# A change to a kernel

A Trainium2 kernel in raw Bass. Each change is traced through the code before it is run; then its result is given, and at the end why.

## The inputs

From the reference program:

~~~python
kernel_name = 'mk_recurrent_d1_jaxref_r4_6f8e87'
~~~

The reference program's inputs, by name, type and shape:

~~~text
L0_attn_x: float32 [4, 512, 512]
L0_attn_w_qkv: float32 [512, 1536]
L0_attn_w_out: float32 [512, 512]
L0_attn_q_gamma: float32 [32]
L0_attn_k_gamma: float32 [32]
L0_ffn_wq_gate: int32 [1408, 512]
L0_ffn_s_gate: float32 [1408]
L0_ffn_wq_up: int32 [1408, 512]
L0_ffn_s_up: float32 [1408]
L0_ffn_wq_down: int32 [512, 1408]
L0_ffn_s_down: float32 [512]
~~~

## The kernel

This version passes the check below. Parts that the changes do not touch are left out, as marked.

~~~python
from contextlib import ExitStack
import numpy as np
import concourse.bass as bass
from concourse import mybir
ALU = mybir.AluOpType
ACT = mybir.ActivationFunctionType
AX = mybir.AxisListType
F32 = mybir.dt.float32
F32R = mybir.dt.float32r
BF16 = mybir.dt.bfloat16
I32 = mybir.dt.int32
B, N, H = 4, 512, 512
NH = 16
HD = H // NH
P = 128
TB = N // P
KT = H // P
G = 4
HG = NH // G
GC = HG * HD
HID = 1408
MT = HID // P
LN_EPS, RMS_EPS, THETA, NEG, ZERO = 1e-5, 1e-6, 10000.0, -1e30, 128.0
SCALE = 1.0 / float(np.sqrt(HD))
VW = 2 * HD + 1
KS = 3 * HD
VR = 4
ST_OPS = [[(0, 0, 512)], [(1, 0, 384), (3, 384, 128)], [(2, 0, 256)]]
TURN = ()
SM_OPS = [[(0, 1, 2, 3)], [(0, 1), (2, 3)], [(0,), (1,), (2,), (3,)], [(0,), (1,), (2,), TURN, (3,)]]
SM_BASE = [sum(len(o) for o in SM_OPS[:t]) for t in range(TB)]
SM_UNIT = sum(len(o) for o in SM_OPS)
NOP = len(ST_OPS)
ST_W = [sum(o[2] for o in ops) for ops in ST_OPS]
ST_AT = [sum(ST_W[:e]) for e in range(NOP)]
UO = HG * NOP
def wait(eng, sem, value):
    if isinstance(value, int) and value <= 0:
        return
    eng.wait_ge(sem, value)
def wait_slot(eng, sem, n, pos, ring=2):
    value = n - pos if pos < ring - 1 else n - ring + 1
    if isinstance(value, int) and value <= 0:
        return
    eng.wait_ge(sem, value)
def build(nc, x, w_qkv, w_out, q_gamma, k_gamma, w_gate, s_gate, w_up, s_up, w_down, s_down,
          cos_tab, sin_tab, ident, ident_b, mask_s, mask_t, s_dram, rd_dram, xnt_dram, out):
    top = ExitStack()
    with top:
        def sem(name):
            return top.enter_context(nc.semaphore(name))
        def tiles(stack):
            def sb(name, shape, dt=F32):
                return stack.enter_context(nc.sbuf_tensor(name, shape, dt))
            return sb
        psum = [top.enter_context(nc.psum_tensor(f"bank{n}", [P, 512], F32)) for n in range(8)]
        QKV_PS, X_PS, W_PS, ST_PS, PV_PS = psum[0:2], psum[2:4], psum[4], psum[5:7], psum[7]
        GU_PS, DN_PS = psum[0:4], psum[4:8]
        pa = ExitStack()
        sb = tiles(pa)
# ... lines 61 to 63 left out
        wo_l = sb("wo_l", [P, KT, H], F32R)
        xnt_h = sb("xnt_h", [P, KT, N], F32R)
        xnt_l = sb("xnt_l", [P, KT, N], F32R)
        idf = sb("idf", [P, P])
        idr = sb("idr", [P, P], F32R)
        idb = sb("idb", [P, P], BF16)
        msk_s = sb("msk_s", [P, P], BF16)
        msk_t = sb("msk_t", [P, P], BF16)
        gam = sb("gam", [P, 2, HD])
        cg = sb("cg", [P, TB, 2, HD])
        sg = sb("sg", [P, TB, 2, HD])
        half = sb("half", [P, 8])
        xr = sb("xr", [P, TB, H])
        st6 = sb("st6", [P, 2, 8])
        mv = sb("mv", [P, 2, 8])
        ve = sb("ve", [P, 2, 8])
# ... lines 80 to 92 left out
        mx = sb("mx", [P, HG * TB])
        mrow0 = sb("mrow0", [TB, P], F32R)
        mrow = sb("mrow", [(HG - 1) * TB, P], F32R)
        den16 = sb("den16", [P, HG * TB])
        rd16 = sb("rd16", [P, HG * TB])
        with ExitStack() as early:
            stage = tiles(early)("stage", [P, KT, G * 3 * GC + H])
        pf = sb("pf", [P, sum(ST_W)])
        ph = sb("ph", [P, sum(ST_W)], F32R)
        pl = sb("pl", [P, sum(ST_W)], F32R)
        oraw = sb("oraw", [VW, HG, N])
        oh = sb("oh", [P, N])
        ol = sb("ol", [P, N])
        rdb = sb("rdb", [P, N])
        on_h = sb("on_h", [P, G, N], F32R)
        on_l = sb("on_l", [P, G, N], F32R)
        s_sb = sb("s_sb", [P, 2, H])
        pa.close()
        pbs = ExitStack()
        sb = tiles(pbs)
        wgu = sb("wgu", [P, MT, KT, 2 * P], F32R)
        wd = sb("wd", [P, MT, H], F32R)
        xb_h = sb("xb_h", [P, 2, KT, N], F32R)
        xb_l = sb("xb_l", [P, 2, KT, N], F32R)
        ht_h = sb("ht_h", [P, MT, N], F32R)
        ht_l = sb("ht_l", [P, MT, N], F32R)
        wst = sb("wst", [P, 2, KT * 2 * P], I32)
        sgu = sb("sgu", [P, 2, MT])
        sdb = sb("sdb", [P, H])
        gs = sb("gs", [P, 2, N])
        hf = sb("hf", [P, 2, N])
        yt = sb("yt", [P, 2, H])
        gt = sb("gt", [P, 2, H])
        xs = sb("xs", [P, 2, 2, H])
        res = sb("res", [P, 2, H])
        pbs.close()
        c_in = sem("c_in")
        w_in = [sem(f"w_in{g}") for g in range(G + 1)]
# ... lines 131 to 135 left out
        xs_out = sem("xs_out")
        qkv_full, sq_ok, vh_ok, ss_ok, rr_ok = (sem(n) for n in ("qkv_full", "sq_ok", "vh_ok", "ss_ok", "rr_ok"))
        qn_ok, vl_ok, rope_ok, qp_ok = (sem(n) for n in ("qn_ok", "vl_ok", "rope_ok", "qp_ok"))
        th_ok, tl_ok, tq_full, tk_full = (sem(n) for n in ("th_ok", "tl_ok", "tq_full", "tk_full"))
        tq_ev, tk_ev = sem("tq_ev"), sem("tk_ev")
        sm_full, sm_ok, mt_full, mt_ok, m_in = (sem(n) for n in ("sm_full", "sm_ok", "mt_full", "mt_ok", "m_in"))
        m0_in = sem("m0_in")
        st_full, p_ok, pl_ok, pv_ok, o_ev = (sem(n) for n in ("st_full", "p_ok", "pl_ok", "pv_ok", "o_ev"))
        og_in, d_in, rd_ok, rd_out, rb_in = (sem(n) for n in ("og_in", "d_in", "rd_ok", "rd_out", "rb_in"))
        os_ok, on_ok, onh_ok, onl_ok = (sem(n) for n in ("os_ok", "on_ok", "onh_ok", "onl_ok"))
        wo_full, s_ev = sem("wo_full"), sem("s_ev")
        s_out = [sem("s_out0"), sem("s_out1")]
        a_act, a_dve, a_pool = sem("a_act"), sem("a_dve"), sem("a_pool")
        ws_in = [sem("ws_in0"), sem("ws_in1")]
        wc_ok, wd_ok, c2_in = sem("wc_ok"), sem("wd_ok"), sem("c2_in")
        xb_in = [sem("xb_in0"), sem("xb_in1")]
        gu_full, gs_ok, hf_ok, hh_ok, hl_ok = (sem(n) for n in ("gu_full", "gs_ok", "hf_ok", "hh_ok", "hl_ok"))
        dn_full, y_ok, g_ok, sgx_ok, res_ok = (sem(n) for n in ("dn_full", "y_ok", "g_ok", "sgx_ok", "res_ok"))
        xs_in = [sem("xs_in0"), sem("xs_in1")]
        r_out = [sem("r_out0"), sem("r_out1")]
        block = top.enter_context(nc.Block())
        def run_beats(eng, beat):
            for c in range(-8, 8):
                beat(0, c)
            with eng.Fori(0, B - 1) as r:
                for c in range(8, 24):
                    beat(r, c)
            for c in range(8, 25):
                beat(B - 1, c)
        def there(index, count):
            return not isinstance(index, int) or 0 <= index < count
        SM_A, SM_B, SM_C = [(0,), (0,), (0,), (0, 1)], [(), (1,), (1,), (2, 3)], [(), (), (2, 3), (4,)]
        NB = B * G * TB
        def at(c, first):
            d, t = divmod(c - first, 16)
            return (d, t) if t < TB else (0, None)
        def sm_count(r, c):
            return SM_UNIT * 4 * r + SM_UNIT * (c // 4) + SM_BASE[c % 4]
# ... lines 174 to 179 left out
        def _(sp):
            load_x(sp, 0, 0)
            load_x(sp, 0, 1)
            sp.dma_start(idf[:], ident).then_inc(c_in, 16)
            sp.dma_start(stage[:, :, 0:3 * GC], w_qkv[:, :, 0:3 * GC]).then_inc(w_in[0], 16)
            load_x(sp, 0, 2)
            load_x(sp, 0, 3)
            for g in range(1, G):
                sp.dma_start(stage[:, :, g * 3 * GC:(g + 1) * 3 * GC],
                             w_qkv[:, :, g * 3 * GC:(g + 1) * 3 * GC]).then_inc(w_in[g], 16)
            sp.dma_start(stage[:, :, G * 3 * GC:], w_out).then_inc(w_in[G], 16)
            def gather(i, h):
                wait(sp, o_ev, 4 * i + h + 1)
                wait(sp, onl_ok, i)
                sp.dma_start(oh[HD * h:HD * h + HD, :], oraw[0:HD, h, :]).then_inc(og_in, 16)
                sp.dma_start(ol[HD * h:HD * h + HD, :], oraw[HD:2 * HD, h, :]).then_inc(og_in, 16)
            def den_out(i):
                wait(sp, rd_ok, i)
                sp.dma_start(den16[:], oraw[2 * HD:VW, :, :].rearrange("o h (a n) -> o (h a) n", n=HG * TB)
                             ).then_inc(d_in, 16)
            def den_in(i):
                wait(sp, rd_ok, i + 1)
                sp.dma_start(rd_dram[0:1, :].rearrange("o (p n) -> (o p) n", n=HG * TB),
                             rd16[:]).then_inc(rd_out, 16)
                wait(sp, rd_out, 16 * (i + 1))
                wait(sp, on_ok, i)
                sp.dma_start(rdb[:], rd_dram.rearrange("o (h n) -> (o h) n", h=HG).rearrange(
                    "h (o n) -> h o n", o=1).to_broadcast([HG, HD, N])).then_inc(rb_in, 16)
            def beat(r, c):
                if there(16 * r + c - 1, NB):
                    i, h = 4 * r + (c - 1) // 4, (c - 1) % 4
                    gather(i, h)
                    if h == HG - 1:
                        den_out(i)
                        den_in(i)
                d, t = at(c, 9)
                if t == TB - 1 and there(r + 1 + d, B):
                    nb = r + 1 + d
                    wait(sp, xt_hi, 4 * nb + 4)
                    wait(sp, xt_lo, 4 * nb + 4)
                    for n, t_ in ((0, xnt_h), (1, xnt_l)):
                        dst = xnt_dram[n, nb] if isinstance(nb, int) else \
                            xnt_dram[n, bass.ds(nb, 1)].rearrange("o p k n -> (o p) k n")
                        sp.dma_start(dst, t_[:].bitcast(F32)).then_inc(xs_out, 16)
            run_beats(sp, beat)
            sp.wait_ge(a_act, 1)
            sp.wait_ge(a_dve, 1)
            sp.wait_ge(a_pool, 1)
            sp.wait_ge(wo_full, 4 * B)
            sp.wait_ge(s_out[0], 16 * (2 * B + 1))
            sp.wait_ge(s_out[1], 16 * (2 * B + 1))
            sp.wait_ge(xs_out, 32 * B)
            def load_xb(b, par):
                for n, t in ((0, xb_h), (1, xb_l)):
                    src = xnt_dram[n, b] if isinstance(b, int) else \
                        xnt_dram[n, bass.ds(b, 1)].rearrange("o p k n -> (o p) k n")
                    sp.dma_start(t[:, par].bitcast(F32), src).then_inc(xb_in[par], 16)
            load_xb(0, 0)
            for m in range(MT):
                if m >= 2:
                    sp.wait_ge(wc_ok, m - 1)
                sp.dma_start(wst[:, m % 2, :], w_gate[m].rearrange("p k n -> p (k n)")).then_inc(ws_in[m % 2], 16)
                if m == 0:
                    sp.dma_start(sgu[:, 0, :], s_gate).then_inc(c2_in, 16)
                    sp.dma_start(sgu[:, 1, :], s_up).then_inc(c2_in, 16)
                    sp.dma_start(sdb[:], s_down.to_broadcast([P, H])).then_inc(c2_in, 16)
            for q in range(MT):
                n = MT + q
                sp.wait_ge(wc_ok, n - 1)
                sp.dma_start(wst[:, n % 2, 0:H], w_down[q]).then_inc(ws_in[n % 2], 16)
            def load_xs(b, t):
                n = 4 * b + t
                wait_slot(sp, res_ok, n, t)
                rows = slice(t * P, (t + 1) * P)
                for a, src in ((0, x), (1, s_dram)):
                    v = src[b, rows, :] if isinstance(b, int) else \
                        src[bass.ds(b, 1), rows, :].rearrange("o p d -> (o p) d")
                    sp.dma_start(xs[:, t % 2, a, :], v).then_inc(xs_in[t % 2], 16)
            def store(b, t):
                n = 4 * b + t
                wait(sp, res_ok, n + 1)
                v = out[bass.ds(b, 1), t * P:(t + 1) * P, :].rearrange("o p d -> (o p) d")
                sp.dma_start(v, res[:, t % 2, :]).then_inc(r_out[t % 2], 16)
            with sp.Fori(0, B // 2) as bb:
                for e in range(2):
                    b = 2 * bb + e
                    if e == 0:
                        wait(sp, gu_full, MT * (2 * bb))
                        load_xb(b + 1, 1)
                    else:
                        wait(sp, gu_full, MT * (2 * bb + 1))
                        load_xb(2, 0)
                    for t in range(TB):
                        load_xs(b, t)
                        if t >= 1:
                            store(b, t - 1)
                    store(b, TB - 1)
            for n in range(2):
                sp.wait_ge(r_out[n], 16 * 2 * B)
                sp.wait_ge(xb_in[n], 32 * (B // 2 + (n == 0)))
        @block.gpsimd
        def _(pool):
            pool.memset(kst[KS:KS + 1, :, :, :].bitcast(F32), 1.0).then_inc(ones_ok, 1)
            pool.wait_ge(ones_ok, 1)
            pool.memset(half[:], -0.5).then_inc(ones_ok, 1)
            pool.memset(sq[:, :, :, HD:HD + 1], HD * RMS_EPS).then_inc(ones_ok, 1)
            pool.memset(va[:, :, :, :, 2 * HD:VW].bitcast(F32), 1.0).then_inc(ones_ok, 1)
            pool.wait_ge(c_in, 16 * 8)
            for a in range(2):
                for t in range(TB):
                    pool.tensor_tensor(cg[:, t, a, :], ctab[:, t, :], gam[:, a, :], ALU.mult).then_inc(tab_ok, 1)
                    for lo, hi in ((0, HD // 2), (HD // 2, 0)):
                        pool.tensor_tensor(sg[:, t, a, lo:lo + HD // 2], stab[:, t, lo:lo + HD // 2],
                                           gam[:, a, hi:hi + HD // 2], ALU.mult).then_inc(tab_ok, 1)
            pool.wait_ge(tab_ok, 2 * TB * 3)
            def rstd_block(b, t):
                n = 4 * b + t
                wait(pool, ln_v, n + 1)
                pool.tensor_tensor(rstd[:, t % 2, 0:1], ve[:, t % 2, 0:1], half[:, 0:1], ALU.pow).then_inc(ln_r, 1)
            def inv_rms(n, s):
                wait(pool, ss_ok, n + 1)
                pool.tensor_tensor(rr[:, s, :], ss[:, s, :], half[:], ALU.pow).then_inc(rr_ok, 1)
            def rope(n, s, t):
                wait(pool, qn_ok, n + 1)
# ... lines 304 to 313 left out
                op.then_inc(rope_ok, 1)
            def out_sum(i):
                wait(pool, og_in, 16 * 2 * HG * (i + 1))
                pool.tensor_tensor(oh[:], oh[:], ol[:], ALU.add).then_inc(os_ok, 1)
            def norm(i):
                wait(pool, os_ok, i + 1)
                wait(pool, rb_in, 16 * (i + 1))
                pool.tensor_tensor(oh[:], oh[:], rdb[:], ALU.mult).then_inc(on_ok, 1)
            def beat(r, c):
                j, k = 16 * r + c, c % 4
                if there(j + 6, NB):
                    inv_rms(j + 6, (c + 6) % 2)
                if there(j + 6, NB):
                    rope(j + 6, (c + 6) % 2, (c + 6) % 4)
                d, t = at(c, 8)
                if t is not None and there(r + 1 + d, B):
                    rstd_block(r + 1 + d, t)
                if k == 1 and there(4 * r + (c - 5) // 4, B * G):
                    out_sum(4 * r + (c - 5) // 4)
                if k == 2 and there(4 * r + (c - 6) // 4, B * G):
                    norm(4 * r + (c - 6) // 4)
            run_beats(pool, beat)
            pool.sem_inc(a_pool, 1)
        @block.scalar
        def _(act):
            for dst, src in ((idb[:], ident_b), (msk_s[:], mask_s), (msk_t[:], mask_t), (ctab, cos_tab),
                             (stab, sin_tab), (gam[:, 0, :], q_gamma.to_broadcast([P, HD])),
                             (gam[:, 1, :], k_gamma.to_broadcast([P, HD]))):
                act.dma_start(dst, src).then_inc(c_in, 16)
            def split_w(g):
                act.wait_ge(w_in[g], 16)
                if g < G:
                    cols = slice(g * 3 * GC, (g + 1) * 3 * GC)
                    act.activation(wq_h[:, :, cols], stage[:, :, cols], ACT.Copy).then_inc(w_hi, 1)
                else:
                    act.activation(wo_h[:], stage[:, :, G * 3 * GC:], ACT.Copy).then_inc(w_hi, 1)
            def xt_high(b, t):
                n = 4 * b + t
                wait(act, xt_full, n + 1)
                if t == 0:
                    wait(act, xs_out, 32 * b)
                wait(act, qkv_full, 4 * (4 * b - 1) + t + 1)
                act.activation(xnt_h[:, :, t * P:(t + 1) * P], W_PS[:].rearrange("p (k n) -> p k n", k=KT),
                               ACT.Copy).then_inc(xt_hi, 1)
            def square(n, s, v, t):
                wait(act, qkv_full, n + 1)
                wait(act, ss_ok, n - 1)
                act.activation(sq[:, s, :, 0:HD], QKV_PS[s][:, 0:2 * GC].rearrange("p (h d) -> p h d", d=HD),
# ... lines 362 to 378 left out
            def k_evac(n, par, t):
                wait(act, tk_full, n + 1)
                act.activation(kst[0:KS, par, :, t * P:(t + 1) * P],
                               W_PS[0:KS, :].rearrange("p (h n) -> p h n", h=HG), ACT.Copy).then_inc(tk_ev, 1)
# ... lines 383 to 418 left out
            def s_store(b, t):
                wait(act, s_ev, 4 * b + t + 1)
                dst = s_dram[b, t * P:(t + 1) * P, :] if isinstance(b, int) else \
                    s_dram[bass.ds(b, 1), t * P:(t + 1) * P, :].rearrange("o p d -> (o p) d")
                act.dma_start(dst, s_sb[:, t % 2, :]).then_inc(s_out[t % 2], 16)
            def beat(r, c):
                j, k = 16 * r + c, c % 4
                attend, turned = there(j, NB), there(j + 5, NB)
                if c == 0 and isinstance(r, int) and r == 0:
                    act.wait_ge(w_lo, G + 1)
                d_s, t_s = at(c, 20)
                s_on = t_s is not None and there(r + d_s, B)
                def q_out():
                    if turned:
                        q_evac(j + 5, (c + 5) // 4 % 2, (c + 5) % 4)
                def o_out():
                    if there(j - 1, NB):
                        o_evac(j - 1, 4 * r + (c - 1) // 4, (c - 1) % 4)
                def xn_out():
                    d, t = at(c, 9)
                    if t is not None and there(r + 1 + d, B):
                        xt_high(r + 1 + d, t)
                if turned:
                    t_high(j + 5, (c + 5) % 2)
                if c == 8 and there(r + 1, B):
                    wait(act, xt_full, 4 * (r + 1))
                    for t in range(TB):
                        load_x(act, r + 1, t)
                if attend:
                    exps(j, c, 0)
                xn_out()
                if attend:
                    exps(j, c, 1)
                if s_on:
                    s_evac(r + d_s, t_s)
                if k == 3 and there(4 * r + (c - 7) // 4, B * G):
                    o_high(4 * r + (c - 7) // 4, (c - 7) // 4 % 4)
                q_out()
                if isinstance(r, int) and r == 0 and -6 <= c <= -3:
                    split_w(c + 7)
                o_out()
                if attend:
                    exps(j, c, 2)
                if k == 3 and there(j + 4, NB):
                    m0_out(r, c + 4, (c + 4) // 4 % 2)
                if k == 3 and there(j + 4, NB):
                    m_evac(4 * r + (c + 4) // 4, (c + 4) // 4 % 2)
                if turned:
                    k_evac(j + 5, (c + 5) // 4 % 2, (c + 5) % 4)
                if there(j + 7, NB):
                    square(j + 7, (c + 7) % 2, (c + 7) // 4 % VR, (c + 7) % 4)
                if k == 3 and there(j + 4, NB):
                    m_out(4 * r + (c + 4) // 4, (c + 4) // 4 % 2)
                if s_on:
                    s_store(r + d_s, t_s)
            act.sem_inc(s_out[0], 16)
            act.sem_inc(s_out[1], 16)
            split_w(0)
            run_beats(act, beat)
            act.sem_inc(a_act, 1)
            act.wait_ge(c2_in, 48)
            def gate(b, m):
                n = MT * b + m
                wait(act, gu_full, n + 1)
                wait_slot(act, hf_ok, n, m)
                act.activation(gs[:, GP(m), :], GU_PS[2 * GP(m)][:], ACT.Silu,
                               scale=sgu[:, 0, m:m + 1]).then_inc(gs_ok, 1)
            def high(b, m):
                n = MT * b + m
                wait(act, hf_ok, n + 1)
                if m == 0:
                    wait(act, dn_full, 4 * b)
                act.activation(ht_h[:, m, :], hf[:, GP(m), :], ACT.Copy).then_inc(hh_ok, 1)
            def outer(b, t):
                n = 4 * b + t
                wait(act, y_ok, n + 1)
                wait_slot(act, sgx_ok, n, t)
                act.activation(gt[:, t % 2, :], yt[:, t % 2, :], ACT.Silu).then_inc(g_ok, 1)
            odd = [0]
            def GP(m):
                return (m + odd[0]) % 2
            with act.Fori(0, B // 2) as bb:
                for e in range(2):
                    odd[0] = e * MT % 2
                    b = 2 * bb + e
                    for m in range(MT):
                        gate(b, m)
                        if m:
                            high(b, m - 1)
                    high(b, MT - 1)
                    for t in range(TB):
                        outer(b, t)
        @block.vector
        def _(dve):
            dve.wait_ge(c_in, 16 * 8)
            dve.tensor_copy(idr[:], idf[:]).then_inc(idr_ok, 1)
            def split_w(g):
                dve.wait_ge(w_hi, g + 1)
                if g < G:
                    cols = slice(g * 3 * GC, (g + 1) * 3 * GC)
                    dve.tensor_tensor(wq_l[:, :, cols], stage[:, :, cols], wq_h[:, :, cols].bitcast(F32),
                                      ALU.subtract).then_inc(w_lo, 1)
                else:
                    dve.tensor_tensor(wo_l[:], stage[:, :, G * 3 * GC:], wo_h[:].bitcast(F32),
                                      ALU.subtract).then_inc(w_lo, 1)
            def ln_stats(b, t):
                n = 4 * b + t
                s = t % 2
                wait(dve, x_in[t], 16 * (b + 1))
                dve.bn_stats(st6[:, s, 0:6], xr[:, t, :]).then_inc(ln_s, 1)
                wait(dve, ln_s, n + 1)
                dve.tensor_copy(st6[:, s, 6:7], st6[:, s, 0:1])
                dve.bn_aggr(mv[:, s, 0:2], st6[:, s, 0:6]).then_inc(ln_a, 1)
                wait(dve, ln_a, n + 1)
                dve.tensor_scalar(ve[:, s, 0:1], mv[:, s, 1:2], LN_EPS, None, ALU.add).then_inc(ln_v, 1)
            def ln_apply(b, t):
                n = 4 * b + t
# ... lines 536 to 593 left out
            def recip(i):
                wait(dve, d_in, 16 * (i + 1))
                wait(dve, rd_out, 16 * i)
                dve.reciprocal(rd16[:], den16[:]).then_inc(rd_ok, 1)
# ... lines 598 to 601 left out
            def beat(r, c):
                j, k = 16 * r + c, c % 4
                attend, mxs, rms = there(j, NB), there(j + 4, NB), there(j + 6, NB)
                if rms:
                    squares(j + 6, (c + 6) % 2)
                if there(j + 5, NB):
                    t_low(j + 5, (c + 5) % 2)
                if mxs:
                    maxima(r, c + 4, SM_A[k])
                if attend:
                    p_low(j, 0)
                d, t = at(c, 9)
                if t is not None and there(r + 1 + d, B):
                    xt_low(r + 1 + d, t)
                if rms:
                    unit_rms(j + 6, (c + 6) % 2, (c + 6) // 4 % VR, (c + 6) % 4)
                if mxs:
                    maxima(r, c + 4, SM_B[k])
                if isinstance(r, int) and r == 0 and -6 <= c <= -3:
                    split_w(c + 7)
                if attend:
                    p_low(j, 1)
                if k == 1 and there(4 * r + (c - 5) // 4, B * G):
                    recip(4 * r + (c - 5) // 4)
                if mxs:
                    maxima(r, c + 4, SM_C[k])
                if rms:
                    rope_sum(j + 6, (c + 6) % 2)
                d, t = at(c, 8)
                if t is not None and there(r + 1 + d, B):
                    ln_stats(r + 1 + d, t)
                if attend:
                    p_low(j, 2)
                if k == 3 and there(4 * r + (c - 7) // 4, B * G):
                    o_low(4 * r + (c - 7) // 4, (c - 7) // 4 % 4)
                if t is not None and there(r + 1 + d, B):
                    ln_apply(r + 1 + d, t)
            split_w(0)
            run_beats(dve, beat)
            dve.sem_inc(a_dve, 1)
            dve.wait_ge(a_act, 1)
            dve.wait_ge(a_pool, 1)
            dve.wait_ge(wo_full, 4 * B)
            dve.wait_ge(xs_out, 32 * B)
            for m in range(MT):
                dve.wait_ge(ws_in[m % 2], 16 * (m // 2 + 1))
                dve.tensor_scalar(wgu[:, m], wst[:, m % 2, :].rearrange("p (k n) -> p k n", k=KT), -ZERO, None,
                                  ALU.add).then_inc(wc_ok, 1)
            def down_weights():
                for q in range(MT):
                    n = MT + q
                    dve.wait_ge(ws_in[n % 2], 16 * (n // 2 + 1))
                    dve.tensor_scalar(wd[:, q, :], wst[:, n % 2, 0:H], -ZERO, None, ALU.add).then_inc(wc_ok, 1)
            def hidden(b, m, s):
                n = MT * b + m
                wait(dve, gs_ok, n + 1)
                wait_slot(dve, hh_ok, n, m)
                wait_slot(dve, hl_ok, n, m)
                dve.scalar_tensor_tensor(hf[:, s, :], GU_PS[2 * s + 1][:], sgu[:, 1, m:m + 1], gs[:, s, :],
                                         ALU.mult, ALU.mult).then_inc(hf_ok, 1)
            def low(b, m, s):
                n = MT * b + m
                wait(dve, hh_ok, n + 1)
                dve.tensor_tensor(ht_l[:, m, :], hf[:, s, :], ht_h[:, m, :].bitcast(F32),
                                  ALU.subtract).then_inc(hl_ok, 1)
            def scaled(b, t):
                n = 4 * b + t
                wait(dve, dn_full, n + 1)
                wait_slot(dve, g_ok, n, t)
                dve.tensor_tensor(yt[:, t % 2, :], DN_PS[t][:], sdb[:], ALU.mult).then_inc(y_ok, 1)
            def finish(b, t):
                n = 4 * b + t
                s = t % 2
                wait(dve, g_ok, n + 1)
                wait(dve, xs_in[s], 32 * (2 * b + t // 2 + 1))
                wait(dve, r_out[s], 16 * (2 * b + t // 2))
                dve.tensor_tensor(res[:, s, :], gt[:, s, :], xs[:, s, 1, :], ALU.mult).then_inc(sgx_ok, 1)
                wait(dve, sgx_ok, n + 1)
                dve.tensor_tensor(res[:, s, :], res[:, s, :], xs[:, s, 0, :], ALU.add).then_inc(res_ok, 1)
            dve.wait_ge(c2_in, 48)
            down_weights()
            with dve.Fori(0, B // 2) as bb:
                for e in range(2):
                    b = 2 * bb + e
                    for m in range(MT):
                        s = (m + e * MT) % 2
                        hidden(b, m, s)
                        if m:
                            low(b, m - 1, 1 - s)
                    low(b, MT - 1, s)
                    for t in range(TB):
                        scaled(b, t)
                        if t:
                            finish(b, t - 1)
                    finish(b, TB - 1)
        @block.tensor
        def _(pe):
            pe.wait_ge(c_in, 16 * 8)
# ... lines 700 to 786 left out
            def out_proj(b, t, part):
                if t == 0 and part == 0:
                    wait(pe, onl_ok, 4 * b + 4)
                todo = [(o_, w_, g) for o_, w_ in ((on_h, wo_h), (on_l, wo_h), (on_h, wo_l)) for g in range(G)]
                m = len(todo) // 3
                for a, (o_, w_, g) in list(enumerate(todo))[part * m:part * m + m]:
                    op = pe.matmul(W_PS[:], o_[:, g, t * P:(t + 1) * P], w_[:, g, :],
                                   start=(a == 0), stop=(a == len(todo) - 1))
                if part == 2:
                    op.then_inc(wo_full, 1)
            def beat(r, c):
# ... lines 798 to 853 left out
                if t is not None and there(r + d, B):
                    wait(pe, tk_ev, min(j + 6, NB) if isinstance(j, int) else j + 6)
                    if not turned:
                        wait(pe, s_ev, 4 * (r + d) + t)
                    out_proj(r + d, t, 0)
            run_beats(pe, beat)
            pe.wait_ge(s_ev, 4 * B)
            def gate_up(b, par, m, s):
                n = MT * b + m
                wait(pe, wc_ok, m + 1)
                wait_slot(pe, hf_ok, n, m)
                for a in range(2):
                    todo = [(x_, k) for x_ in (xb_h, xb_l) for k in range(KT)]
                    for j, (x_, k) in enumerate(todo):
                        op = pe.matmul(GU_PS[2 * s + a][:], wgu[:, m, k, a * P:(a + 1) * P], x_[:, par, k, :],
                                       start=(j == 0), stop=(j == len(todo) - 1))
                op.then_inc(gu_full, 1)
            def down(b, t):
                n = 4 * b + t
                wait_slot(pe, y_ok, n, t, TB)
                if t == 0:
                    pe.wait_ge(wc_ok, 2 * MT)
                for m in range(MT):
                    if t == 0:
                        wait(pe, hl_ok, MT * b + m + 1)
                    for h_ in (ht_h, ht_l):
                        op = pe.matmul(DN_PS[t][:], h_[:, m, t * P:(t + 1) * P], wd[:, m, :],
                                       start=(m == 0 and h_ is ht_h), stop=(m == MT - 1 and h_ is ht_l))
                op.then_inc(dn_full, 1)
            with pe.Fori(0, B // 2) as bb:
                for e in range(2):
                    b = 2 * bb + e
                    wait(pe, xb_in[e], 32 * (bb + 1))
                    for m in range(MT):
                        gate_up(b, e, m, (m + e * MT) % 2)
                    for t in range(TB):
                        down(b, t)
def kernel(L0_attn_x, L0_attn_w_qkv, L0_attn_w_out, L0_attn_q_gamma, L0_attn_k_gamma,
           L0_ffn_wq_gate, L0_ffn_s_gate, L0_ffn_wq_up, L0_ffn_s_up, L0_ffn_wq_down, L0_ffn_s_down):
    import ml_dtypes
    import concourse.bacc as bacc
    from concourse.bass_utils import run_bass_kernel_spmd
    def ar(a):
        return np.asarray(a)
# ... lines 898 to 926 left out
    d = {k: nc.dram_tensor(k, a.shape, mybir.dt.from_np(a.dtype), kind="ExternalInput").ap()
         for k, a in arrays.items()}
    s_dram = nc.dram_tensor("s_dram", (B, N, H), F32, kind="Internal").ap()
    rd_dram = nc.dram_tensor("rd_dram", (1, HG * N), F32, kind="Internal").ap()
    xnt_dram = nc.dram_tensor("xnt_dram", (2, B, P, KT, N), F32, kind="Internal").ap()
    out = nc.dram_tensor("out", (B, N, H), F32, kind="ExternalOutput").ap()
# ... lines 933 to 938 left out
~~~

## The check

Each version is built for the chip and then run in the instruction-level simulator with its race detector on. The run must end, and the outputs must be finite and agree with the reference within bounds. A version can fail by a data race, a semaphore race, a deadlock, NaN or inf, wrong values, a read of memory that it has not written, or a refusal by the build. The simulator fills memory that was never written with NaN and refuses most reads of bytes that still belong to an earlier tile.

## Change 1, to the kernel above

~~~diff
--- before.py
+++ after.py
@@ -64,6 +64,18 @@
         wo_l = sb("wo_l", [P, KT, H], F32R)
         xnt_h = sb("xnt_h", [P, KT, N], F32R)
         xnt_l = sb("xnt_l", [P, KT, N], F32R)
+        xr = sb("xr", [P, TB, H])
+        with ExitStack() as early:
+            stage = tiles(early)("stage", [P, KT, G * 3 * GC + H])
+        on_h = sb("on_h", [P, G, N], F32R)
+        on_l = sb("on_l", [P, G, N], F32R)
+        oh = sb("oh", [P, N])
+        ol = sb("ol", [P, N])
+        rdb = sb("rdb", [P, N])
+        oraw = sb("oraw", [VW, HG, N])
+        s_sb = sb("s_sb", [P, 2, H])
+        den16 = sb("den16", [P, HG * TB])
+        rd16 = sb("rd16", [P, HG * TB])
         idf = sb("idf", [P, P])
         idr = sb("idr", [P, P], F32R)
         idb = sb("idb", [P, P], BF16)
@@ -73,7 +85,6 @@
         cg = sb("cg", [P, TB, 2, HD])
         sg = sb("sg", [P, TB, 2, HD])
         half = sb("half", [P, 8])
-        xr = sb("xr", [P, TB, H])
         st6 = sb("st6", [P, 2, 8])
         mv = sb("mv", [P, 2, 8])
         ve = sb("ve", [P, 2, 8])
@@ -93,38 +104,28 @@
         mx = sb("mx", [P, HG * TB])
         mrow0 = sb("mrow0", [TB, P], F32R)
         mrow = sb("mrow", [(HG - 1) * TB, P], F32R)
-        den16 = sb("den16", [P, HG * TB])
-        rd16 = sb("rd16", [P, HG * TB])
-        with ExitStack() as early:
-            stage = tiles(early)("stage", [P, KT, G * 3 * GC + H])
         pf = sb("pf", [P, sum(ST_W)])
         ph = sb("ph", [P, sum(ST_W)], F32R)
         pl = sb("pl", [P, sum(ST_W)], F32R)
-        oraw = sb("oraw", [VW, HG, N])
-        oh = sb("oh", [P, N])
-        ol = sb("ol", [P, N])
-        rdb = sb("rdb", [P, N])
-        on_h = sb("on_h", [P, G, N], F32R)
-        on_l = sb("on_l", [P, G, N], F32R)
-        s_sb = sb("s_sb", [P, 2, H])
         pa.close()
         pbs = ExitStack()
         sb = tiles(pbs)
         wgu = sb("wgu", [P, MT, KT, 2 * P], F32R)
+        scales = sb("scales", [P, 2 * KT * G * 3 * GC - MT * KT * 2 * P])
+        sgu = scales[:, 0:2 * MT].rearrange("p (a m) -> p a m", a=2)
+        sdb = scales[:, 2 * MT:2 * MT + H]
+        yt = sb("yt", [P, 2, H])
+        gt = sb("gt", [P, 2, H])
+        res = sb("res", [P, 2, H])
+        spare = sb("spare", [P, 2, H])
+        held = sb("held", [P, 2 * KT * N + TB * H])
+        xs = sb("xs", [P, TB, 2, H])
+        held2 = sb("held2", [P, 3 * N + HG * N + 2 * H + 2 * HG * TB])
         wd = sb("wd", [P, MT, H], F32R)
-        xb_h = sb("xb_h", [P, 2, KT, N], F32R)
-        xb_l = sb("xb_l", [P, 2, KT, N], F32R)
         ht_h = sb("ht_h", [P, MT, N], F32R)
         ht_l = sb("ht_l", [P, MT, N], F32R)
-        wst = sb("wst", [P, 2, KT * 2 * P], I32)
-        sgu = sb("sgu", [P, 2, MT])
-        sdb = sb("sdb", [P, H])
         gs = sb("gs", [P, 2, N])
         hf = sb("hf", [P, 2, N])
-        yt = sb("yt", [P, 2, H])
-        gt = sb("gt", [P, 2, H])
-        xs = sb("xs", [P, 2, 2, H])
-        res = sb("res", [P, 2, H])
         pbs.close()
         c_in = sem("c_in")
         w_in = [sem(f"w_in{g}") for g in range(G + 1)]
@@ -145,13 +146,11 @@
         os_ok, on_ok, onh_ok, onl_ok = (sem(n) for n in ("os_ok", "on_ok", "onh_ok", "onl_ok"))
         wo_full, s_ev = sem("wo_full"), sem("s_ev")
         s_out = [sem("s_out0"), sem("s_out1")]
-        a_act, a_dve, a_pool = sem("a_act"), sem("a_dve"), sem("a_pool")
         ws_in = [sem("ws_in0"), sem("ws_in1")]
-        wc_ok, wd_ok, c2_in = sem("wc_ok"), sem("wd_ok"), sem("c2_in")
-        xb_in = [sem("xb_in0"), sem("xb_in1")]
+        wc_ok, wd_ok, c2_in, xb_in = sem("wc_ok"), sem("wd_ok"), sem("c2_in"), sem("xb_in")
         gu_full, gs_ok, hf_ok, hh_ok, hl_ok = (sem(n) for n in ("gu_full", "gs_ok", "hf_ok", "hh_ok", "hl_ok"))
         dn_full, y_ok, g_ok, sgx_ok, res_ok = (sem(n) for n in ("dn_full", "y_ok", "g_ok", "sgx_ok", "res_ok"))
-        xs_in = [sem("xs_in0"), sem("xs_in1")]
+        xs_in = [sem(f"xs_in{t}") for t in range(TB)]
         r_out = [sem("r_out0"), sem("r_out1")]
         block = top.enter_context(nc.Block())
         def run_beats(eng, beat):
@@ -160,8 +159,12 @@
             with eng.Fori(0, B - 1) as r:
                 for c in range(8, 24):
                     beat(r, c)
-            for c in range(8, 25):
+            for c in range(8, 17):
                 beat(B - 1, c)
+        LAST = B * G - 1
+        O_HIGH, O_PROJ = 4, 5
+        def hidden_tile(m):
+            return [q for q in (2 * m, 2 * m + 1) if 0 <= q < MT]
         def there(index, count):
             return not isinstance(index, int) or 0 <= index < count
         SM_A, SM_B, SM_C = [(0,), (0,), (0,), (0, 1)], [(), (1,), (1,), (2, 3)], [(), (), (2, 3), (4,)]
@@ -205,7 +208,19 @@
                 wait(sp, on_ok, i)
                 sp.dma_start(rdb[:], rd_dram.rearrange("o (h n) -> (o h) n", h=HG).rearrange(
                     "h (o n) -> h o n", o=1).to_broadcast([HG, HD, N])).then_inc(rb_in, 16)
+            def load_xb(b):
+                for n, t in ((0, xnt_h), (1, xnt_l)):
+                    src = xnt_dram[n, b] if isinstance(b, int) else \
+                        xnt_dram[n, bass.ds(b, 1)].rearrange("o p k n -> (o p) k n")
+                    sp.dma_start(t[:].bitcast(F32), src).then_inc(xb_in, 16)
             def beat(r, c):
+                if isinstance(r, int) and r == B - 1 and c == 9:
+                    wait(sp, qkv_full, NB)
+                    wait(sp, xs_out, 32 * B)
+                    load_xb(0)
+                    sp.dma_start(sgu[:, 0, :], s_gate).then_inc(c2_in, 16)
+                    sp.dma_start(sgu[:, 1, :], s_up).then_inc(c2_in, 16)
+                    sp.dma_start(sdb[:], s_down.to_broadcast([P, H])).then_inc(c2_in, 16)
                 if there(16 * r + c - 1, NB):
                     i, h = 4 * r + (c - 1) // 4, (c - 1) % 4
                     gather(i, h)
@@ -222,61 +237,39 @@
                             xnt_dram[n, bass.ds(nb, 1)].rearrange("o p k n -> (o p) k n")
                         sp.dma_start(dst, t_[:].bitcast(F32)).then_inc(xs_out, 16)
             run_beats(sp, beat)
-            sp.wait_ge(a_act, 1)
-            sp.wait_ge(a_dve, 1)
-            sp.wait_ge(a_pool, 1)
-            sp.wait_ge(wo_full, 4 * B)
-            sp.wait_ge(s_out[0], 16 * (2 * B + 1))
-            sp.wait_ge(s_out[1], 16 * (2 * B + 1))
-            sp.wait_ge(xs_out, 32 * B)
-            def load_xb(b, par):
-                for n, t in ((0, xb_h), (1, xb_l)):
-                    src = xnt_dram[n, b] if isinstance(b, int) else \
-                        xnt_dram[n, bass.ds(b, 1)].rearrange("o p k n -> (o p) k n")
-                    sp.dma_start(t[:, par].bitcast(F32), src).then_inc(xb_in[par], 16)
-            load_xb(0, 0)
-            for m in range(MT):
-                if m >= 2:
-                    sp.wait_ge(wc_ok, m - 1)
-                sp.dma_start(wst[:, m % 2, :], w_gate[m].rearrange("p k n -> p (k n)")).then_inc(ws_in[m % 2], 16)
-                if m == 0:
-                    sp.dma_start(sgu[:, 0, :], s_gate).then_inc(c2_in, 16)
-                    sp.dma_start(sgu[:, 1, :], s_up).then_inc(c2_in, 16)
-                    sp.dma_start(sdb[:], s_down.to_broadcast([P, H])).then_inc(c2_in, 16)
             for q in range(MT):
                 n = MT + q
-                sp.wait_ge(wc_ok, n - 1)
-                sp.dma_start(wst[:, n % 2, 0:H], w_down[q]).then_inc(ws_in[n % 2], 16)
+                if q < 2:
+                    sp.wait_ge(wc_ok, n - 1)
+                else:
+                    sp.wait_ge(wd_ok, q - 1)
+                sp.dma_start(xr[:, n % 2, :].bitcast(I32), w_down[q]).then_inc(ws_in[n % 2], 16)
             def load_xs(b, t):
-                n = 4 * b + t
-                wait_slot(sp, res_ok, n, t)
                 rows = slice(t * P, (t + 1) * P)
                 for a, src in ((0, x), (1, s_dram)):
                     v = src[b, rows, :] if isinstance(b, int) else \
                         src[bass.ds(b, 1), rows, :].rearrange("o p d -> (o p) d")
-                    sp.dma_start(xs[:, t % 2, a, :], v).then_inc(xs_in[t % 2], 16)
+                    sp.dma_start(xs[:, t, a, :], v).then_inc(xs_in[t], 16)
             def store(b, t):
-                n = 4 * b + t
-                wait(sp, res_ok, n + 1)
-                v = out[bass.ds(b, 1), t * P:(t + 1) * P, :].rearrange("o p d -> (o p) d")
+                wait(sp, res_ok, 4 * b + t + 1)
+                v = out[b, t * P:(t + 1) * P, :] if isinstance(b, int) else \
+                    out[bass.ds(b, 1), t * P:(t + 1) * P, :].rearrange("o p d -> (o p) d")
                 sp.dma_start(v, res[:, t % 2, :]).then_inc(r_out[t % 2], 16)
-            with sp.Fori(0, B // 2) as bb:
-                for e in range(2):
-                    b = 2 * bb + e
-                    if e == 0:
-                        wait(sp, gu_full, MT * (2 * bb))
-                        load_xb(b + 1, 1)
-                    else:
-                        wait(sp, gu_full, MT * (2 * bb + 1))
-                        load_xb(2, 0)
-                    for t in range(TB):
-                        load_xs(b, t)
-                        if t >= 1:
-                            store(b, t - 1)
-                    store(b, TB - 1)
+            sp.wait_ge(wo_full, 4 * B)
+            sp.wait_ge(s_out[0], 16 * (2 * B + 1))
+            sp.wait_ge(s_out[1], 16 * (2 * B + 1))
+            for t in range(TB):
+                load_xs(0, t)
+            with sp.Fori(1, B) as b:
+                wait(sp, gu_full, MT * b)
+                load_xb(b)
+                for t in range(TB):
+                    store(b - 1, t)
+                    load_xs(b, t)
+            for t in range(TB):
+                store(B - 1, t)
             for n in range(2):
                 sp.wait_ge(r_out[n], 16 * 2 * B)
-                sp.wait_ge(xb_in[n], 32 * (B // 2 + (n == 0)))
         @block.gpsimd
         def _(pool):
             pool.memset(kst[KS:KS + 1, :, :, :].bitcast(F32), 1.0).then_inc(ones_ok, 1)
@@ -333,7 +326,14 @@
                 if k == 2 and there(4 * r + (c - 6) // 4, B * G):
                     norm(4 * r + (c - 6) // 4)
             run_beats(pool, beat)
-            pool.sem_inc(a_pool, 1)
+            out_sum(LAST)
+            norm(LAST)
+            pool.wait_ge(pv_ok, NOP * NB)
+            for q in range(MT):
+                n = MT + q
+                count = len(range(n % 2, MT, 2)) + q // 2 + 1
+                pool.wait_ge(ws_in[n % 2], 16 * count)
+                pool.tensor_scalar(wd[:, q, :], xr[:, n % 2, :].bitcast(I32), -ZERO, None, ALU.add).then_inc(wd_ok, 1)
         @block.scalar
         def _(act):
             for dst, src in ((idb[:], ident_b), (msk_s[:], mask_s), (msk_t[:], mask_t), (ctab, cos_tab),
@@ -461,53 +461,60 @@
                     exps(j, c, 2)
                 if k == 3 and there(j + 4, NB):
                     m0_out(r, c + 4, (c + 4) // 4 % 2)
+                if turned:
+                    k_evac(j + 5, (c + 5) // 4 % 2, (c + 5) % 4)
                 if k == 3 and there(j + 4, NB):
                     m_evac(4 * r + (c + 4) // 4, (c + 4) // 4 % 2)
-                if turned:
-                    k_evac(j + 5, (c + 5) // 4 % 2, (c + 5) % 4)
                 if there(j + 7, NB):
                     square(j + 7, (c + 7) % 2, (c + 7) // 4 % VR, (c + 7) % 4)
                 if k == 3 and there(j + 4, NB):
                     m_out(4 * r + (c + 4) // 4, (c + 4) // 4 % 2)
                 if s_on:
                     s_store(r + d_s, t_s)
+                if isinstance(r, int) and r == B - 1 and c >= 9:
+                    for m in hidden_tile(c - 9):
+                        wait(act, wc_ok, m - 1)
+                        act.dma_start(xr[:, 2 * (m % 2):2 * (m % 2) + 2, :].bitcast(I32).rearrange("p a n -> p (a n)"),
+                                      w_gate[m].rearrange("p k n -> p (k n)")).then_inc(ws_in[m % 2], 16)
             act.sem_inc(s_out[0], 16)
             act.sem_inc(s_out[1], 16)
             split_w(0)
             run_beats(act, beat)
-            act.sem_inc(a_act, 1)
             act.wait_ge(c2_in, 48)
             def gate(b, m):
                 n = MT * b + m
                 wait(act, gu_full, n + 1)
                 wait_slot(act, hf_ok, n, m)
-                act.activation(gs[:, GP(m), :], GU_PS[2 * GP(m)][:], ACT.Silu,
+                act.activation(gs[:, m % 2, :], GU_PS[2 * (m % 2)][:], ACT.Silu,
                                scale=sgu[:, 0, m:m + 1]).then_inc(gs_ok, 1)
             def high(b, m):
                 n = MT * b + m
                 wait(act, hf_ok, n + 1)
                 if m == 0:
                     wait(act, dn_full, 4 * b)
-                act.activation(ht_h[:, m, :], hf[:, GP(m), :], ACT.Copy).then_inc(hh_ok, 1)
+                act.activation(ht_h[:, m, :], hf[:, m % 2, :], ACT.Copy).then_inc(hh_ok, 1)
             def outer(b, t):
                 n = 4 * b + t
                 wait(act, y_ok, n + 1)
                 wait_slot(act, sgx_ok, n, t)
                 act.activation(gt[:, t % 2, :], yt[:, t % 2, :], ACT.Silu).then_inc(g_ok, 1)
-            odd = [0]
-            def GP(m):
-                return (m + odd[0]) % 2
-            with act.Fori(0, B // 2) as bb:
-                for e in range(2):
-                    odd[0] = e * MT % 2
-                    b = 2 * bb + e
-                    for m in range(MT):
-                        gate(b, m)
-                        if m:
-                            high(b, m - 1)
-                    high(b, MT - 1)
-                    for t in range(TB):
-                        outer(b, t)
+            def batch(b):
+                for m in range(MT):
+                    gate(b, m)
+                    if m:
+                        high(b, m - 1)
+                    if isinstance(b, int):
+                        if m == O_HIGH:
+                            o_high(LAST, G - 1)
+                        if 0 < m - O_PROJ <= TB:
+                            s_evac(B - 1, m - O_PROJ - 1)
+                            s_store(B - 1, m - O_PROJ - 1)
+                high(b, MT - 1)
+                for t in range(TB):
+                    outer(b, t)
+            batch(0)
+            with act.Fori(1, B) as b:
+                batch(b)
         @block.vector
         def _(dve):
             dve.wait_ge(c_in, 16 * 8)
@@ -625,6 +632,12 @@
                     recip(4 * r + (c - 5) // 4)
                 if mxs:
                     maxima(r, c + 4, SM_C[k])
+                if isinstance(r, int) and r == B - 1 and c >= 10:
+                    for m in hidden_tile(c - 10):
+                        wait(dve, qkv_full, NB)
+                        wait(dve, ws_in[m % 2], 16 * (m // 2 + 1))
+                        dve.tensor_scalar(wgu[:, m], xr[:, 2 * (m % 2):2 * (m % 2) + 2, :].bitcast(I32).rearrange(
+                            "p a (k n) -> p (a k) n", n=2 * P), -ZERO, None, ALU.add).then_inc(wc_ok, 1)
                 if rms:
                     rope_sum(j + 6, (c + 6) % 2)
                 d, t = at(c, 8)
@@ -638,31 +651,16 @@
                     ln_apply(r + 1 + d, t)
             split_w(0)
             run_beats(dve, beat)
-            dve.sem_inc(a_dve, 1)
-            dve.wait_ge(a_act, 1)
-            dve.wait_ge(a_pool, 1)
-            dve.wait_ge(wo_full, 4 * B)
-            dve.wait_ge(xs_out, 32 * B)
-            for m in range(MT):
-                dve.wait_ge(ws_in[m % 2], 16 * (m // 2 + 1))
-                dve.tensor_scalar(wgu[:, m], wst[:, m % 2, :].rearrange("p (k n) -> p k n", k=KT), -ZERO, None,
-                                  ALU.add).then_inc(wc_ok, 1)
-            def down_weights():
-                for q in range(MT):
-                    n = MT + q
-                    dve.wait_ge(ws_in[n % 2], 16 * (n // 2 + 1))
-                    dve.tensor_scalar(wd[:, q, :], wst[:, n % 2, 0:H], -ZERO, None, ALU.add).then_inc(wc_ok, 1)
-            def hidden(b, m, s):
+            def hidden(b, m):
                 n = MT * b + m
                 wait(dve, gs_ok, n + 1)
                 wait_slot(dve, hh_ok, n, m)
                 wait_slot(dve, hl_ok, n, m)
-                dve.scalar_tensor_tensor(hf[:, s, :], GU_PS[2 * s + 1][:], sgu[:, 1, m:m + 1], gs[:, s, :],
-                                         ALU.mult, ALU.mult).then_inc(hf_ok, 1)
-            def low(b, m, s):
-                n = MT * b + m
-                wait(dve, hh_ok, n + 1)
-                dve.tensor_tensor(ht_l[:, m, :], hf[:, s, :], ht_h[:, m, :].bitcast(F32),
+                dve.scalar_tensor_tensor(hf[:, m % 2, :], GU_PS[2 * (m % 2) + 1][:], sgu[:, 1, m:m + 1],
+                                         gs[:, m % 2, :], ALU.mult, ALU.mult).then_inc(hf_ok, 1)
+            def low(b, m):
+                wait(dve, hh_ok, MT * b + m + 1)
+                dve.tensor_tensor(ht_l[:, m, :], hf[:, m % 2, :], ht_h[:, m, :].bitcast(F32),
                                   ALU.subtract).then_inc(hl_ok, 1)
             def scaled(b, t):
                 n = 4 * b + t
@@ -673,27 +671,31 @@
                 n = 4 * b + t
                 s = t % 2
                 wait(dve, g_ok, n + 1)
-                wait(dve, xs_in[s], 32 * (2 * b + t // 2 + 1))
+                wait(dve, xs_in[t], 32 * (b + 1))
                 wait(dve, r_out[s], 16 * (2 * b + t // 2))
-                dve.tensor_tensor(res[:, s, :], gt[:, s, :], xs[:, s, 1, :], ALU.mult).then_inc(sgx_ok, 1)
+                dve.tensor_tensor(res[:, s, :], gt[:, s, :], xs[:, t, 1, :], ALU.mult).then_inc(sgx_ok, 1)
                 wait(dve, sgx_ok, n + 1)
-                dve.tensor_tensor(res[:, s, :], res[:, s, :], xs[:, s, 0, :], ALU.add).then_inc(res_ok, 1)
+                dve.tensor_tensor(res[:, s, :], res[:, s, :], xs[:, t, 0, :], ALU.add).then_inc(res_ok, 1)
+            def batch(b):
+                for m in range(MT):
+                    hidden(b, m)
+                    if m:
+                        low(b, m - 1)
+                    if isinstance(b, int):
+                        if m == 0:
+                            recip(LAST)
+                        if m == O_HIGH:
+                            o_low(LAST, G - 1)
+                low(b, MT - 1)
+                for t in range(TB):
+                    scaled(b, t)
+                    if t:
+                        finish(b, t - 1)
+                finish(b, TB - 1)
             dve.wait_ge(c2_in, 48)
-            down_weights()
-            with dve.Fori(0, B // 2) as bb:
-                for e in range(2):
-                    b = 2 * bb + e
-                    for m in range(MT):
-                        s = (m + e * MT) % 2
-                        hidden(b, m, s)
-                        if m:
-                            low(b, m - 1, 1 - s)
-                    low(b, MT - 1, s)
-                    for t in range(TB):
-                        scaled(b, t)
-                        if t:
-                            finish(b, t - 1)
-                    finish(b, TB - 1)
+            batch(0)
+            with dve.Fori(1, B) as b:
+                batch(b)
         @block.tensor
         def _(pe):
             pe.wait_ge(c_in, 16 * 8)
@@ -857,22 +859,18 @@
                         wait(pe, s_ev, 4 * (r + d) + t)
                     out_proj(r + d, t, 0)
             run_beats(pe, beat)
-            pe.wait_ge(s_ev, 4 * B)
-            def gate_up(b, par, m, s):
+            def gate_up(b, m):
                 n = MT * b + m
-                wait(pe, wc_ok, m + 1)
                 wait_slot(pe, hf_ok, n, m)
                 for a in range(2):
-                    todo = [(x_, k) for x_ in (xb_h, xb_l) for k in range(KT)]
+                    todo = [(x_, k) for x_ in (xnt_h, xnt_l) for k in range(KT)]
                     for j, (x_, k) in enumerate(todo):
-                        op = pe.matmul(GU_PS[2 * s + a][:], wgu[:, m, k, a * P:(a + 1) * P], x_[:, par, k, :],
+                        op = pe.matmul(GU_PS[2 * (m % 2) + a][:], wgu[:, m, k, a * P:(a + 1) * P], x_[:, k, :],
                                        start=(j == 0), stop=(j == len(todo) - 1))
                 op.then_inc(gu_full, 1)
             def down(b, t):
                 n = 4 * b + t
                 wait_slot(pe, y_ok, n, t, TB)
-                if t == 0:
-                    pe.wait_ge(wc_ok, 2 * MT)
                 for m in range(MT):
                     if t == 0:
                         wait(pe, hl_ok, MT * b + m + 1)
@@ -880,14 +878,27 @@
                         op = pe.matmul(DN_PS[t][:], h_[:, m, t * P:(t + 1) * P], wd[:, m, :],
                                        start=(m == 0 and h_ is ht_h), stop=(m == MT - 1 and h_ is ht_l))
                 op.then_inc(dn_full, 1)
-            with pe.Fori(0, B // 2) as bb:
-                for e in range(2):
-                    b = 2 * bb + e
-                    wait(pe, xb_in[e], 32 * (bb + 1))
-                    for m in range(MT):
-                        gate_up(b, e, m, (m + e * MT) % 2)
-                    for t in range(TB):
-                        down(b, t)
+            def batch(b):
+                wait(pe, xb_in, 32 * (b + 1))
+                for m in range(MT):
+                    if isinstance(b, int):
+                        wait(pe, wc_ok, m + 1)
+                    gate_up(b, m)
+                    if isinstance(b, int) and 0 <= m - O_PROJ < TB:
+                        wait(pe, s_ev, 4 * (B - 1) + m - O_PROJ)
+                        for part in range(3):
+                            out_proj(B - 1, m - O_PROJ, part)
+                if isinstance(b, int):
+                    pe.wait_ge(s_ev, 4 * B)
+                    pe.wait_ge(o_ev, NB)
+                    pe.wait_ge(wd_ok, MT)
+                for t in range(TB):
+                    down(b, t)
+            pe.wait_ge(sm_ok, SM_UNIT * B * G)
+            pe.wait_ge(vl_ok, NB)
+            batch(0)
+            with pe.Fori(1, B) as b:
+                batch(b)
 def kernel(L0_attn_x, L0_attn_w_qkv, L0_attn_w_out, L0_attn_q_gamma, L0_attn_k_gamma,
            L0_ffn_wq_gate, L0_ffn_s_gate, L0_ffn_wq_up, L0_ffn_s_up, L0_ffn_wq_down, L0_ffn_s_down):
     import ml_dtypes
~~~

### Trace

1. The diff in order.
   - `pa`: `xr`, `stage`, `on_h`, `on_l`, `oh`, `ol`, `rdb`, `oraw`, `s_sb`, `den16`, `rd16` move up behind `xnt_l`.
   - `pbs`: new `scales`, `spare`, `held`, `held2`; `xs` grows to TB slots; `xb_h`, `xb_l`, `wst` go.
   - Semaphores: `a_*` go, `xb_in` becomes one, `xs_in` becomes four.
   - Beats end at c=16; `LAST`, `O_HIGH`, `O_PROJ`, `hidden_tile` added.
   - sp: `load_xb(0)` and scales at c=9; `w_down` into `xr`; new load/store loop.
   - pool: `out_sum(LAST)`, `norm(LAST)`, conversion to `wd`.
   - act: `k_evac` before `m_evac`; `w_gate` DMAs into `xr`; tail work in `batch`.
   - dve: `wgu` conversions in beats 10 to 15; `recip(LAST)`, `o_low(LAST)` in `batch`.
   - pe: `gate_up` reads `xnt_h`/`xnt_l`; last `out_proj` interleaved.

2. Overlay, in 4-byte elements per partition. `wgu` is 11*4*256 = 11264 and `scales` 12288-11264 = 1024, together the two `wq` halves if the left-out lines put them first. `sgu`+`sdb` need 22+512 = 534, which fits. `yt`, `gt`, `res`, `spare` are 4096, the `wo` pair. `held` 6144 covers `xnt_h`, `xnt_l`, `xr`. `xs` 4096 covers `on_h`, `on_l`. `held2` is 1536+2048+1024+32 = 4640, exactly `oh`, `ol`, `rdb`, `oraw`, `s_sb`, `den16`, `rd16`. `wd` then begins at 31264, where `idf` begins.

3. Space. `pbs` is 31264+5632+11264+2048 = 50208 elements, 200832 bytes. The Trainium skill's SBUF page gives about 208 KiB usable, so about 12,000 remain. `stage` (8192) lies under `on_h`..`s_sb` (8704), so `pa` neither grows nor lets `stage` touch `idf`. The first overwriters of `stage` follow the `w_lo` wait at act c=0: `o_evac` directly, `gather` through `o_ev`.

4. Does the c=9 `load_xb(0)` overwrite live `xnt_h`? It waits `qkv_full` 64 and `xs_out` 128. The last projection is index 63, squared at j+7 with c=8 (48+8+7). The fourth batch's spill is issued at r=2, c=12. Readers and writers are finished; the same `qkv_full` wait guards `scales` and the DVE writes to `wgu`.

5. Does the `w_gate` DMA hit `xr` still in layer norm? The last `ln_apply` is for batch 3 at r=2, c=11. Act has passed `xt_full` 16 in `xt_high(3, 3)` at r=2, c=12, so the write at r=3, c=9 is later.

6. Gate ring. Act c=9 loads m=0,1; c=10 loads 2,3 after `wc_ok` 1,2; c=14 loads 10 after `wc_ok` 9. DVE converts 0,1 at c=10 and 10 at c=15. Could act at the end of beat 10 block DVE? DVE needs act's beat-10 `exps` 0 and 1 first, already issued. At c=13 `recip(14)` precedes the conversion; its `d_in` comes from sp c=12, whose `o_ev` 60 act gives in beat 12. No cycle shows.

7. `w_down` slots. q=0 has n=11 and writes `xr[:, 1, :]`, while gate tile 10 occupies `xr[:, 0:2]`. The wait is `wc_ok` 10, so conversion 10 (the eleventh) is not covered by it. Is it covered elsewhere? Before this loop sp runs beat c=16: index 63, i=15, h=3, hence `den_in(15)` with `wait(sp, rd_ok, 16)`. That increment is `recip(LAST)`, issued by DVE in `batch(0)` after every conversion. The PSUM page calls VectorE's queue strict FIFO and says engine-attached updates fire on completion. So the read of tile 10 is over when sp reaches q=0; the weak constant is backed by `rd_ok`.

8. Counts for `ws_in`: parity 1 has five gate loads, then q=0 is the sixth; parity 0 has six, then q=1 is the seventh. Pool computes 5+0+1 and 6+0+1. q=2 waits `wd_ok` 1, the release of q=0's slot. Each further load follows a consumer that met the previous total.

9. Pool's `wd` write covers `idf`, masks and more. It waits `pv_ok` 3*64 after `norm(LAST)`. Units in the left-out `p_v` cannot be read. Constants, tables and operands there were consumed by PE before its last PV; output buffers were moved into `held2`. Pool reads SBUF only, and `tensor_scalar` int32 to F32R repeats the form DVE used; no printed rule bars it on pool.

10. Tail cycle? `recip(LAST)` comes after `hidden(0, 0)`, which needs gs, then `gate_up(0, 0)`, then `xb_in` 32 issued at sp c=9: no need of `recip`. Then sp gives `rb_in`, pool `on_ok` 16, act `o_high` at m=4, DVE `o_low` at m=4, PE `out_proj` after `gate_up(0, 5)`. That `gate_up` needs `hf_ok` 4 and, from DVE's beats, `wc_ok` 6. `out_proj` t=1 after m=6 waits `s_ev` 13, given by act at m=6 after gate 6, which PE already fed. It closes through t=3.

11. PSUM. `gate_up` takes banks 0 to 3 after `vl_ok` 64 and `sm_ok` 12*16 = 192. `down` takes 4 to 7 after `s_ev` 16, `o_ev` 64, and PE's own wait on exponentials for PV. Later batches restart parity: m=10 and next m=0 share banks 0,1, but `wait_slot` at m=0 asks `hf_ok` 11b, and `hidden` at m=0 asks `hh_ok` and `hl_ok` 11b. m=1 asks 11b as well, covering m=9.

12. Output side. `yt`/`gt`/`res` are written after `dn_full`, behind all `out_proj`. `xs` loads wait `wo_full` 16 and `s_out` 144. In the loop, `store(b-1, t)` waits `res_ok` before `load_xs(b, t)` reuses slot t. `xnt` is refilled after `gu_full` 11b. Final `r_out` is 128 each, eight stores per parity.

13. `k_evac` before `m_evac`: could `turn_k` need this beat's `mt_ok`? PE's order and `max_turn` are left out. The `TURN` entry in `SM_OPS` suggests a slot in the score ring, not proof. This stays open, without printed evidence of a cycle.

14. `gs`, `hf`, `ht_h`, `ht_l` cover old attention operands. Act writes `gs` after `gu_full` 1, and PE matmuls complete in program order, so PV reads are done.

15. Weighing: the riskiest new access is q=0's DMA into `xr[:, 1, :]`, closed by `wait(sp, rd_ok, i + 1)` in `den_in` at c=16. The remaining doubts are the evacuation swap and pool's conversion; neither leads to a shown failure. The forecast is a pass.

Verdict before the run: it passes the check (chance of passing: 76 in 100).

### Result

The version passed the check.

## Why change 1 passed

A near version failed with a data race:

~~~text
RaceCondition: Single-core race (core 0)
WRITE(gs) without proper synchronization with prior op READ(den16) which is DVE instruction #849, but this WRITE is only synchronized with DVE instructions through #846.
Prior Instruction I-3895 : DVE Reciprocal wait:S[rd_out]>=240 out=[dt.float32@rd16_set:[[16, 128], [1, 16]]] in=[dt.float32@den16_set:[[16, 128], [1, 16]]]  update:S[rd_ok]++1
Current Instruction I-2369 : ACT Activation wait:S[gu_full]>=2 out=[dt.float32@gs_set+512:[[1024, 128], [1, 512]]] in=[dt.float32@bank2_set:[[512, 128], [1, 512]], 0, dt.float32@scales_set+1:[[1024, 128], [1, 1]], 0] func=ActivationFunctionType.Silu  update:S[gs_ok]++1
~~~

From that version to this one:

~~~diff
--- before.py
+++ after.py
@@ -75,4 +75,6 @@
         oraw = sb("oraw", [VW, HG, N])
         s_sb = sb("s_sb", [P, 2, H])
+        den16 = sb("den16", [P, HG * TB])
+        rd16 = sb("rd16", [P, HG * TB])
         idf = sb("idf", [P, P])
         idr = sb("idr", [P, P], F32R)
@@ -103,6 +105,4 @@
         mrow0 = sb("mrow0", [TB, P], F32R)
         mrow = sb("mrow", [(HG - 1) * TB, P], F32R)
-        den16 = sb("den16", [P, HG * TB])
-        rd16 = sb("rd16", [P, HG * TB])
         pf = sb("pf", [P, sum(ST_W)])
         ph = sb("ph", [P, sum(ST_W)], F32R)
@@ -121,5 +121,5 @@
         held = sb("held", [P, 2 * KT * N + TB * H])
         xs = sb("xs", [P, TB, 2, H])
-        held2 = sb("held2", [P, 3 * N + HG * N + 2 * H])
+        held2 = sb("held2", [P, 3 * N + HG * N + 2 * H + 2 * HG * TB])
         wd = sb("wd", [P, MT, H], F32R)
         ht_h = sb("ht_h", [P, MT, N], F32R)
~~~

The attention tail now runs inside the feed-forward phase. Beats stop at c=16, so `recip(LAST)` is issued in DVE's `batch(0)` after `hidden(0, 0)`, and the `a_act`/`a_dve`/`a_pool` waits are gone. Act's `gate(0, 1)` writes the second `gs` slot after `gu_full` 2 only: `wait_slot(act, hf_ok, 1, 1)` gives value 0 and emits no wait. Nothing orders that write after the reciprocal.

The layout makes the order unnecessary. `den16` and `rd16` stand behind `s_sb`, and `held2` is `3 * N + HG * N + 2 * H + 2 * HG * TB` = 1536+2048+1024+32 = 4640 elements, which no instruction accesses by that name. Up to its end the `pbs` tiles take 31264 elements, the same total as `pa` up to `idf` (assuming the left-out lines hold the two `wq` tiles and `wo_h`). So `wd` and everything after it lie clear of them.

The near version kept both tiles behind `mrow` and `held2` 32 elements shorter. There `gs_set+512`, written on `gu_full`>=2, fell on `den16`, still read by the Reciprocal waiting on `rd_out`>=240 = 16*15, which is `recip(15)`. Act was ordered only through DVE #846, the read was #849. The message names the pair. The rule, that overlaid bytes need an ordered reader and writer, comes from the message.

On a chip. No chip run of this version is shown, and a pass in the simulator leaves that open.

The trace in hindsight. The forecast was right. Step 2 holds the deciding fact, the 4640 sum with `den16` and `rd16` in `held2`, but no step says that act's early `gs` write would otherwise meet `recip(LAST)`. Step 14 treats `gs` only against PV reads, and step 15 ranks another access as riskiest. The `rd_ok` argument of step 7 is sound.

Step 9 is false in "output buffers were moved into `held2`": `on_h` and `on_l` lie under `xs`; the other output buffers are in `held2`. Its "consumed by PE" is also too wide: `half`, which lies under `wd`, is read by Pool in `inv_rms` and `rstd_block`, and Pool's own wait for `os_ok` 16 in `norm(LAST)`, raised by its later `out_sum(LAST)`, puts those reads before the write.

The pass settles, for the simulator, step 13's `k_evac` order and step 9's Pool conversion. Steps 9, 11 and 13 rested partly on left-out lines, and step 2 on the assumed `wq` tiles.

To carry over. When a phase barrier is removed and a tail instruction moves into the next phase, list every buffer that instruction still reads or writes, the small ones too, and check which new-phase tile overlays it and whether that tile's first writer waits for it.
